# A change to a kernel

A Trainium2 kernel in raw Bass. Each change is traced through the code before it is run; then its result is given, and at the end why.

## The inputs

The reference program's inputs, by name, type and shape:

~~~text
x: float32 [16, 128, 256]
ctx_2048: float32 [16, 128, 256]
mask_BxS2_bk0: bool [16, 128]
L0_xattn_wq: float32 [256, 256]
L0_xattn_bq: float32 [256]
L0_xattn_wkv: float32 [512, 256]
L0_xattn_bkv: float32 [512]
L0_xattn_wp: float32 [256, 256]
L0_xattn_bp: float32 [256]
L0_ffn_attn_norm_w: float32 [256]
L0_ffn_q_w: float32 [2048, 256]
L0_ffn_k_w: float32 [512, 256]
L0_ffn_v_w: float32 [512, 256]
L0_ffn_o_w: float32 [256, 2048]
L0_ffn_q_norm_w: float32 [128]
L0_ffn_k_norm_w: float32 [128]
L0_ffn_ffn_norm_w: float32 [256]
L0_ffn_gate_w: float32 [8, 256]
L0_ffn_wg: float32 [8, 176, 256]
L0_ffn_wu: float32 [8, 176, 256]
L0_ffn_wd: float32 [8, 256, 176]
L1_ffn_w_gate: float32 [1024, 256]
L1_ffn_w_up: float32 [1024, 256]
L1_ffn_w_down: float32 [256, 1024]
L1_ffn_subln_weight: float32 [1024]
L2_xattn_q_w: float32 [256, 256]
L2_xattn_q_b: float32 [256]
L2_xattn_k_w: float32 [256, 256]
L2_xattn_k_b: float32 [256]
L2_xattn_v_w: float32 [256, 256]
L2_xattn_v_b: float32 [256]
L2_xattn_k_img_w: float32 [256, 256]
L2_xattn_k_img_b: float32 [256]
L2_xattn_v_img_w: float32 [256, 256]
L2_xattn_v_img_b: float32 [256]
L2_xattn_o_w: float32 [256, 256]
L2_xattn_o_b: float32 [256]
L2_xattn_norm_q_w: float32 [256]
L2_xattn_norm_k_w: float32 [256]
L2_xattn_norm_k_img_w: float32 [256]
L2_ffn_A: float32 [64, 16, 256]
L2_ffn_B: float32 [64, 256, 16]
L2_ffn_W: float32 [256, 256]
L2_ffn_bias: float32 [256]
L3_xattn_Wq: float32 [256, 256]
L3_xattn_bq: float32 [256]
L3_xattn_Wkv: float32 [256, 512]
L3_xattn_bkv: float32 [512]
L3_xattn_Wp: float32 [256, 256]
L3_xattn_bp: float32 [256]
L3_ffn_gate_w: float32 [8, 256]
L3_ffn_expert_gate: float32 [8, 176, 256]
L3_ffn_expert_up: float32 [8, 176, 256]
L3_ffn_expert_down: float32 [8, 256, 176]
L3_ffn_shared_gate: float32 [352, 256]
L3_ffn_shared_up: float32 [352, 256]
L3_ffn_shared_down: float32 [256, 352]
~~~

## The kernel

This version passes the check below. Parts that the changes do not touch are left out, as marked.

~~~python
import itertools
from contextlib import ExitStack
import concourse.bass as bass
from concourse import mybir
F32 = mybir.dt.float32
BF16 = mybir.dt.bfloat16
F16 = mybir.dt.float16
U16 = mybir.dt.uint16
U8 = mybir.dt.uint8
ALU = mybir.AluOpType
ACT = mybir.ActivationFunctionType
X = mybir.AxisListType.X
RMAX = bass.bass_isa.ReduceOp.max
RADD = bass.bass_isa.ReduceOp.add
P = 128
B = 16
D = 256
# ... lines 18 to 20 left out
E, I, ISH = 8, 176, 352
# ... lines 22 to 24 left out
PAIR = 2
# ... lines 26 to 33 left out
W_BIT = dict(wg=DC * F, wu=DC * F, wd=F // P * D, g=F)
W_XATT2 = dict(wq=DC * D, wk=DC * D, wv=DC * D, wo=DC * D, bq=D, bk=D, bv=D, bo=D, nq=D, nk=D)
W_ARROW = dict(a=DC * AR * RR, b=AR * RR // P * D, w=DC * D, bias=D)
# ... lines 37 to 42 stand in the diff
def part(arena, layout, name):
    names = list(layout)
    at = sum(layout[k] for k in names[:names.index(name)])
    return arena[:, at:at + layout[name]]
# ... lines 47 to 103 left out
def hand_on(sp, k, hand):
    for which, dram in hand["next"]:
        sp.dma_start(k["head"][:, which], pair_of(dram, 0)).then_inc(k["first_loaded"], 16)
# ... lines 107 to 113 stand in the diff
def xatt0(nc, k, x_in, x_out, ctx_T, arena, load_next, hand):
    XR, XB, CR = 4, 9, 4
    with ExitStack() as ctx:
        def sb(name, shape, dt=F32):
            return ctx.enter_context(nc.sbuf_tensor("xatt0_" + name, shape, dt))
        def w(name):
            return part(arena, W_XATT0, name)
# ... lines 121 to 126 left out
        S = k["psum"][:, 0:4, :].rearrange("p g (c m) -> p g c m", c=4)
# ... lines 128 to 134 left out
        YB = k["psum"][:, 7, 0:D]
# ... lines 136 to 182 left out
        def _(sp):
# ... lines 184 to 188 left out
            def load_x(t):
# ... lines 190 to 196 left out
                sp.dma_start(x_tile(t), x_in[t]).then_inc(s[f"x_loaded{t % XR}"], 16)
# ... lines 198 to 219 left out
        def _(pool):
# ... lines 221 to 224 left out
            def keep(t):
                x_ready(pool, t)
                if t >= XB:
                    pool.wait_ge(s["y"], t - XB + 1)
                nc.gpsimd.tensor_tensor(xr[:, t % XB], x_tile(t), w("bp"), ALU.add).then_inc(s["kept"], 1)
# ... lines 230 to 235 left out
            def scale_keys():
                pool.wait_ge(s["columns"], 1)
                wk = w("wk").rearrange("p (c d) -> p c d", c=DC)
                nc.gpsimd.tensor_tensor(wk, wk, col[:, 0].unsqueeze(1).to_broadcast([P, DC, D]), ALU.mult).then_inc(s["keys_scaled"], 1)
# ... lines 240 to 250 left out
        def _(act):
# ... lines 252 to 274 left out
            def exp(t):
                act.wait_ge(s["sT_psum"], t + 1)
                nc.scalar.activation(pT[:, :, 0:2], S[:, :, 0:2], ACT.Exp, scale=HD ** -0.5).then_inc(s["exped"], 1)
            def exp_rest(t):
                nc.scalar.activation(pT[:, :, 2:4], S[:, :, 2:4], ACT.Exp, scale=HD ** -0.5).then_inc(s["exped"], 1)
# ... lines 280 to 314 left out
        def _(dve):
# ... lines 316 to 326 left out
            nc.vector.tensor_copy(wide[:], wsm[:, :, 1:2].to_broadcast([P, 2 * DC, P])).then_inc(s["wide"], 1)
# ... lines 328 to 383 left out
            def output(t):
# ... lines 385 to 389 left out
                nc.vector.tensor_tensor(o[:].rearrange("p (h d) -> p h d", h=NH), OG[:, :, 0:HD],
                                        rd[:].unsqueeze(2).to_broadcast([P, NH, HD]), ALU.mult).then_inc(s["o_norm"], 1)
# ... lines 392 to 399 left out
            def residual(t):
# ... lines 401 to 403 left out
                nc.vector.scalar_tensor_tensor(ys[:, t % 2], YB, osm[:, t % 3, 1:2], col[:, 1], ALU.mult, ALU.mult).then_inc(s["y_scaled"], 1)
# ... lines 405 to 418 left out
        def _(pe):
# ... lines 420 to 432 left out
            def scores(t):
                pe.wait_ge(s["qT"], t + 1)
                if t >= 1:
                    pe.wait_ge(s["exped"], 2 * t)
# ... lines 437 to 460 left out
            def attend(t):
                pe.wait_ge(s["exped"], 2 * t + 2)
# ... lines 463 to 565 left out
def gqa(nc, k, x_in, hid_out, arena, load_next, hand):
# ... lines 567 to 572 left out
    with ExitStack() as ctx:
        def sb(name, shape, dt=F32):
            return ctx.enter_context(nc.sbuf_tensor("gqa_" + name, shape, dt))
# ... lines 576 to 583 left out
        S = BIG.rearrange("p b (c m) -> p b c m", c=4)
# ... lines 585 to 650 left out
        def _(pool):
            def causal_mask():
                nc.gpsimd.memset(cmask[:], 0.0).then_inc(s["mask_made"], 1)
                pool.wait_ge(s["mask_made"], 1)
                nc.gpsimd.affine_select(out=cmask[:], in_=cmask[:], compare_op=ALU.is_ge, fill=NEG, base=0,
                                        pattern=[[-1, P]], channel_multiplier=1).then_inc(s["mask_made"], 1)
# ... lines 657 to 821 left out
        def _(pe):
# ... lines 823 to 877 left out
            def attend(t):
                pe.wait_ge(s["v_copied"], t + 1)
                for b in range(4):
# ... lines 881 to 883 left out
                    else:
                        pe.wait_ge(s["shifted"], t * 4 + b + 1)
# ... lines 886 to 908 left out
def moe(nc, k, layout, x_in, src_in, out, arena, load_next, hand, ternary=None):
# ... lines 910 to 918 left out
    with ExitStack() as ctx:
        def sb(name, shape, dt=F32):
            return ctx.enter_context(nc.sbuf_tensor(("moe0_" if first else "moe3_") + name, shape, dt))
# ... lines 922 to 931 left out
        YB = k["psum"][:, 7, :]
# ... lines 933 to 939 left out
        tok = sb("tok", [P, PAIR, D])
# ... lines 941 to 965 left out
        def _(sp):
            def load_h(i):
                if i == NI - 1:
                    sp.wait_ge(k["last_stored"], hand["last"])
                if i >= 2:
                    if first:
                        sp.wait_ge(s["tok"], i - 1)
                        sp.wait_ge(s["res"], i - 1)
                    else:
                        sp.wait_ge(s["srcT_psum"], i - 1)
                sp.dma_start(h_pair(i), pair_of(src_in, i)).then_inc(s[f"h_loaded{i % 2}"], 16)
            def load_x(i):
                if i >= XR:
                    sp.wait_ge(s["y"], i - XR + 1)
                sp.dma_start(x_pair(i), pair_of(x_in, i)).then_inc(s[f"x_loaded{i % XR}"], 16)
# ... lines 981 to 988 left out
            for i in range(NI + 2):
# ... lines 990 to 995 left out
                if i == 4 and hand["next"]:
                    sp.wait_ge(s["y"], 1)
                    sp.wait_ge(s["tok"], 1)
                    sp.wait_ge(s["res"], 1)
# ... lines 1000 to 1006 left out
        def _(pool):
            nc.gpsimd.iota(index[:, 0], pattern=[[-1, E]], base=E, channel_multiplier=0, allow_small_or_imprecise_dtypes=True)
            nc.gpsimd.iota(index[:, 1], pattern=[[1, E]], base=1, channel_multiplier=0, allow_small_or_imprecise_dtypes=True).then_inc(s["tables"], 1)
            def residual_in(i):
                x_ready(pool, i)
                if first:
                    h_ready(pool, i)
                    nc.gpsimd.tensor_tensor(flat(x_pair(i)), flat(x_pair(i)), flat(h_pair(i)), ALU.add).then_inc(s["res"], 1)
# ... lines 1015 to 1017 left out
            def rstd(i):
                pool.wait_ge(s["var"], i + 1)
                nc.gpsimd.tensor_tensor(sm[:, 1], sm[:, 0], k["neg_half"][:].to_broadcast([P, PAIR]), ALU.pow).then_inc(s["rstd"], 1)
# ... lines 1021 to 1023 left out
            def combine(i, j):
                pool.wait_ge(s["weights"], i + 1)
                pool.wait_ge(s["h_part"], i * SEQ + (j + 1) * NC)
                hv = h[:, i % 2, j].rearrange("p (e i) -> p e i", i=I)
                nc.gpsimd.tensor_tensor(hv, hv, cw[:, i % 2, j].unsqueeze(2).to_broadcast([P, SETS, I]), ALU.mult).then_inc(s["h_done"], 1)
# ... lines 1029 to 1049 left out
        def _(act):
# ... lines 1051 to 1056 left out
            def exp(i):
                act.wait_ge(s["shifted"], i + 1)
                nc.scalar.activation(flat(rt[:, 1]), flat(rt[:, 0]), ACT.Exp).then_inc(s["exped"], 1)
# ... lines 1060 to 1115 left out
        def _(dve):
# ... lines 1117 to 1142 left out
            def norm(i):
# ... lines 1144 to 1151 left out
                last.then_inc(s["tok"], 1)
            def logits(i):
                L = FB[:, 0:PAIR * E].rearrange("p (j e) -> p j e", j=PAIR)
                dve.wait_ge(s["logit_psum"], i + 1)
                nc.vector.tensor_reduce(sm[:, 3], L, X, ALU.max).then_inc(s["lmax"], 1)
                dve.wait_ge(s["lmax"], i + 1)
                nc.vector.tensor_tensor(rt[:, 0], L, sm[:, 3].unsqueeze(2).to_broadcast([P, PAIR, E]), ALU.subtract).then_inc(s["shifted"], 1)
            def route(i):
# ... lines 1160 to 1162 left out
                dve.wait_ge(s["exped"], i + 1)
# ... lines 1164 to 1199 left out
                nc.vector.tensor_tensor(cw[:, i % 2, :, 0:E], rt[:, 9], wide(sm[:, 10]), ALU.mult).then_inc(s["weights"], 1)
# ... lines 1201 to 1208 left out
            def residual(i):
                dve.wait_ge(s["y_psum"], (i + 1) * PAIR)
                if first:
                    dve.wait_ge(s["res"], i + 1)
                if i >= 2:
                    dve.wait_ge(s[f"stored{i % 2}"], i // 2 * 16)
                nc.vector.tensor_tensor(flat(y[:, i % 2]), YB, flat(x_pair(i)), ALU.add).then_inc(s["y"], 1)
# ... lines 1216 to 1265 left out
        def _(pe):
# ... lines 1267 to 1269 left out
            def turn_src(i):
                h_ready(pe, i)
                if i >= 1:
                    pe.wait_ge(s["shifted"], i)
# ... lines 1274 to 1285 left out
            def turn_tok(i):
                pe.wait_ge(s["tok"], i + 1)
                if first and i >= 1:
                    pe.wait_ge(s["shifted"], i)
# ... lines 1290 to 1294 left out
            def logits(i):
# ... lines 1296 to 1299 left out
                last.then_inc(s["logit_psum"], 1)
            def gate_up(i, q):
# ... lines 1302 to 1307 left out
                for bank, wt, sem in ((GB, wg, "g_psum"), (UB, wu, "u_psum")):
# ... lines 1309 to 1332 left out
            for i in range(NI + 2):
# ... lines 1334 to 1336 left out
                for j in range(PAIR):
# ... lines 1338 to 1361 left out
                    if not first and front and j == 0:
                        turn_tok(i)
                    if back:
# ... lines 1365 to 1371 stand in the diff
    WORDS = DC * XI + 2 * D
    STRIDE = B * P
    GROUPS = [(0, 6), (6, 12), (12, B)]
    SHARED_CHUNKS = [(0, P), (P, P), (2 * P, ISH - 2 * P)]
    RR_, YR = 8, 4
    blocks_at = 11
    with ExitStack() as ctx:
        def sb(name, shape, dt=F32):
            return ctx.enter_context(nc.sbuf_tensor("moe3_" + name, shape, dt))
        def w(name):
            return part(arena, W_MOE3, name)
# ... lines 1383 to 1389 stand in the diff
            kept_stored0 kept_stored1 kept_stored2 kept_stored3
            gathered0 gathered1 gathered2 gathered3 first_added y stored0 stored1 stored2 stored3""")
        GB = k["psum"][:, 0, 0:ISH]
# ... lines 1393 to 1404 left out
        YB = k["psum"][:, 7, D:2 * D]
        before = sb("before", [P, P], BF16)
# ... lines 1407 to 1409 left out
        count = sb("count", [P, NB])
        cum = sb("cum", [P, len(GROUPS) + 1, E], BF16)
        xk = sb("xk", [P, B, D])
        ht = sb("ht", [P, 2, PAIR, D])
        srcT = sb("srcT", [P, PAIR, DC, P])
# ... lines 1415 to 1421 stand in the diff
        pick = sb("pick", [P, 2, B, E])
        sel = sb("sel", [P, B, E], BF16)
# ... lines 1424 to 1430 stand in the diff
        bs = sb("bs", [P, 4, NB])
        bi = sb("bi", [P, 2, NB], mybir.dt.int32)
# ... lines 1433 to 1445 stand in the diff
        def flat(t):
            return t.rearrange("p j d -> p (j d)")
        def pair(t, i):
            return t[:, i * PAIR:(i + 1) * PAIR]
# ... lines 1450 to 1459 left out
        def _(sp):
            def load_h(i):
# ... lines 1462 to 1464 left out
                    sp.wait_ge(s["srcT_psum"], i - 1)
                sp.dma_start(h_pair(i), pair_of(src_in, i)).then_inc(s[f"h_loaded{i % 2}"], 16)
            def load_x(r, a, b):
# ... lines 1468 to 1480 stand in the diff
            load_h(1)
            load_x(0, 2, 4)
            load_x(1, 4, 8)
            load_x(2, 8, 16)
            for i in range(2, NI):
# ... lines 1486 to 1499 stand in the diff
        @block.gpsimd
        def _(pool):
            def bias(i):
# ... lines 1503 to 1510 left out
                x = k["head"][:, 0] if i == 0 else pair(xk, i)
                nc.gpsimd.tensor_tensor(pair(xk, i), x, w("bp").unsqueeze(1).to_broadcast([P, PAIR, D]), ALU.add).then_inc(s["biased"], 1)
            def rstd(i):
                pool.wait_ge(s["var"], i + 1)
                nc.gpsimd.tensor_tensor(sm[:, 1], sm[:, 0], k["neg_half"][:].to_broadcast([P, PAIR]), ALU.pow).then_inc(s["rstd"], 1)
            def scatter(g):
# ... lines 1517 to 1534 stand in the diff
            nc.gpsimd.iota(index[:], pattern=[[-1, E]], base=E, channel_multiplier=0, allow_small_or_imprecise_dtypes=True)
            nc.gpsimd.iota(cum[:, 0], pattern=[[B, E]], base=0, channel_multiplier=0, allow_small_or_imprecise_dtypes=True)
            nc.gpsimd.iota(upto[:], pattern=[[1, E], [-1, E]], base=1, channel_multiplier=0, allow_small_or_imprecise_dtypes=True)
            nc.gpsimd.iota(count[:], pattern=[[1, NB]], base=0, channel_multiplier=0, allow_small_or_imprecise_dtypes=True).then_inc(s["tables"], 1)
# ... lines 1539 to 1543 left out
                    bias(i + 1)
                for g in group_after(i - 3):
                    scatter(g)
# ... lines 1547 to 1556 stand in the diff
                act.wait_ge(s["srcT_psum"], i + 1)
                if i >= 1:
                    act.wait_ge(s["p_psum"], i)
                nc.scalar.copy(srcT[:].rearrange("p j c m -> p (j c m)"), SRC).then_inc(s["srcT"], 1)
# ... lines 1561 to 1566 stand in the diff
                nc.scalar.activation(rt[:, 1, a:b], rt[:, 0, a:b], ACT.Exp).then_inc(s["exped"], 1)
            def shared_silu(t):
                act.wait_ge(s["g_psum"], t + 1)
# ... lines 1570 to 1579 left out
            def copy_rows(n):
                act.wait_ge(s["rows_turned"], n + 1)
# ... lines 1582 to 1593 left out
                nc.scalar.copy(bhT[:, n % 2].rearrange("p c m -> p (c m)"), HT).then_inc(s["hidden_copied"], 1)
            for i in range(NI + 1):
                if i < NI:
# ... lines 1597 to 1602 stand in the diff
                        exp(g)
                    if i == NI:
                        shared_silu(i - 1)
# ... lines 1606 to 1609 left out
            for n in range(NB + 2):
                if n < NB:
                    copy_rows(n)
                if 1 <= n <= NB:
# ... lines 1614 to 1620 left out
        def _(dve):
            steps = itertools.count(1)
            def chained(instruction):
                instruction.then_inc(s["route"], 1)
                dve.wait_ge(s["route"], next(steps))
# ... lines 1626 to 1640 left out
            def norm(i):
# ... lines 1642 to 1644 left out
                last.then_inc(s["tok"], 1)
            def keep_logits(i):
                dve.wait_ge(s["logit_psum"], i + 1)
                nc.vector.tensor_copy(pair(rt[:, 5], i), LOGITS).then_inc(s["logit_kept"], 1)
            def shift(g):
                a, b = GROUPS[g]
                dve.wait_ge(s["logit_kept"], b // PAIR)
                nc.vector.tensor_reduce(rs[:, 0, a:b], rt[:, 5, a:b], X, ALU.max).then_inc(s["lmax"], 1)
                dve.wait_ge(s["lmax"], g + 1)
                nc.vector.tensor_tensor(rt[:, 0, a:b], rt[:, 5, a:b], wide(rs[:, 0, a:b], b - a), ALU.subtract).then_inc(s["shifted"], 1)
            def choose(g):
# ... lines 1656 to 1659 left out
                dve.wait_ge(s["exped"], g + 1)
# ... lines 1661 to 1663 left out
                for c in range(2):
                    left = prob if c == 0 else rest
                    chained(nc.vector.tensor_reduce(rs[:, 3 + c, a:b], left, X, ALU.max))
                    chained(nc.vector.tensor_tensor(tied, left, wide(rs[:, 3 + c, a:b], m), ALU.is_equal))
                    chained(nc.vector.tensor_tensor(tied, tied, spots, ALU.mult))
                    chained(nc.vector.tensor_reduce(rs[:, 5, a:b], tied, X, ALU.max))
                    chained(nc.vector.tensor_tensor(pick[:, c, a:b], tied, wide(rs[:, 5, a:b], m), ALU.is_equal))
                    if c == 0:
                        chained(nc.vector.scalar_tensor_tensor(rest, pick[:, 0, a:b], -2.0, prob, ALU.mult, ALU.add))
                nc.vector.tensor_tensor(sel[:, a:b], pick[:, 0, a:b], pick[:, 1, a:b], ALU.add).then_inc(s["chosen"], 1)
                dve.wait_ge(s["chosen"], g + 1)
                chained(nc.vector.tensor_reduce(rs[:, 5, 0:E], sel[:, a:b].rearrange("p t e -> p e t"), X, ALU.add))
# ... lines 1676 to 1682 stand in the diff
                for c in range(2):
                    nc.vector.tensor_tensor(at_e[:, c, a:b], PLACE[:, a:b], pick[:, c, a:b], ALU.mult).then_inc(s["place"], 1)
                dve.wait_ge(s["place"], 3 * g + 2)
                nc.vector.tensor_reduce(at_f[:, :, a:b], at_e[:, :, a:b], X, ALU.add).then_inc(s["place"], 1)
                dve.wait_ge(s["place"], 3 * g + 3)
                nc.vector.tensor_copy(at_i[:, :, a:b], at_f[:, :, a:b]).then_inc(s["placed"], 1)
            def blocks():
                total, near, blocks_e, lead, ends = (be[:, m] for m in range(5))
                eb = [P, NB, E]
                dve.wait_ge(s["rank_psum"], len(GROUPS))
                chained(nc.vector.tensor_scalar(near, TOTAL, 1.0 / P, 0.49609375, ALU.mult, ALU.add))
# ... lines 1694 to 1705 left out
                nc.vector.tensor_copy(bi[:], bs[:, 2:4]).then_inc(s["block_table"], 1)
# ... lines 1707 to 1711 left out
            def residual(t):
                dve.wait_ge(s["shared_y"], t + 1)
                dve.wait_ge(s["tok"], t // PAIR + 1)
                nc.vector.tensor_tensor(xk[:, t], YS, xk[:, t], ALU.add).then_inc(s["residual"], 1)
# ... lines 1716 to 1718 left out
                    dve.wait_ge(s["hidden_turned"], n - 1)
                nc.vector.tensor_tensor(bh[:, n % 2], bsg[:, n % 2], GU[n % 2][:, I:XI], ALU.mult).then_inc(s["block_h"], 1)
            def block_keep(n):
# ... lines 1722 to 1740 stand in the diff
                    shared_product(i - 1)
                stats(i)
                if i >= 2:
                    residual(i - 2)
                    for g in group_after(i - 2):
                        place(g)
# ... lines 1747 to 1785 left out
        def _(pe):
# ... lines 1787 to 1808 left out
            def turn_tok(i):
                pe.wait_ge(s["tok"], i + 1)
                if i >= 1:
                    pe.wait_ge(s["logit_kept"], i)
# ... lines 1813 to 1817 left out
            def logits(i):
# ... lines 1819 to 1823 left out
                last.then_inc(s["logit_psum"], 1)
            def rank(g):
                a, b = GROUPS[g]
                pe.wait_ge(s["chosen"], g + 1)
                if g >= 1:
                    pe.wait_ge(s["place"], 3 * g - 1)
                if g >= 1:
                    pe.wait_ge(s["counted"], g)
# ... lines 1832 to 1840 left out
                last.then_inc(s["rank_psum"], 1)
# ... lines 1842 to 1856 left out
            def shared_down(t):
# ... lines 1858 to 1860 left out
                if t == blocks_at:
                    pe.wait_ge(s["block_kept"], NB)
# ... lines 1863 to 1865 left out
            def turn_rows(n):
                pe.wait_ge(s[f"rows_loaded{n % RR_}"], (n // RR_ + 1) * 16)
# ... lines 1868 to 1871 left out
                last.then_inc(s["rows_turned"], 1)
# ... lines 1873 to 1886 left out
            def block_down(n, at):
                pe.wait_ge(s["hidden_copied"], n + 1)
                if n >= 1:
                    pe.wait_ge(s["block_kept"], n)
# ... lines 1891 to 1924 left out
            pe.wait_ge(s["block_table"], 1)
            place = {}
# ... lines 1927 to 1943 left out
def xatt2(nc, k, x_in, x_out, ctx_T, arena, load_next, hand):
    XR, XB, CR = 4, 10, 5
    with ExitStack() as ctx:
        def sb(name, shape, dt=F32):
            return ctx.enter_context(nc.sbuf_tensor("xatt2_" + name, shape, dt))
# ... lines 1949 to 1954 left out
        S = k["psum"][:, 0:4, :].rearrange("p g (c m) -> p g c m", c=4)
# ... lines 1956 to 1960 left out
        YB = k["psum"][:, 7, 0:D]
# ... lines 1962 to 1998 left out
        def _(sp):
# ... lines 2000 to 2004 left out
            def load_x(t):
# ... lines 2006 to 2012 left out
                sp.dma_start(x_tile(t), x_in[t]).then_inc(s[f"x_loaded{t % XR}"], 16)
# ... lines 2014 to 2040 left out
        def _(pool):
# ... lines 2042 to 2044 left out
            def keep(t):
                pool.wait_ge(s["normed"], t + 1)
                x_ready(pool, t)
                if t >= XB:
                    pool.wait_ge(s["y"], t - XB + 1)
                nc.gpsimd.tensor_tensor(xr[:, t % XB], x_tile(t), w("bo"), ALU.add).then_inc(s["kept"], 1)
# ... lines 2051 to 2055 left out
            def rms(t):
                pool.wait_ge(s["ms_eps"], t + 1)
                nc.gpsimd.tensor_tensor(sm[:, t % 2, 6:8], sm[:, t % 2, 4:6], k["neg_half"][:].to_broadcast([P, 2]), ALU.pow).then_inc(s["rms"], 1)
# ... lines 2059 to 2066 left out
        def _(act):
# ... lines 2068 to 2090 left out
            def exp(t):
                act.wait_ge(s["sT_psum"], t + 1)
                for h in range(2):
                    c = slice(2 * h, 2 * h + 2)
                    nc.scalar.activation(pT[:, :, c], S[:, :, c], ACT.Exp, scale=HD ** -0.5).then_inc(s["exped"], 1)
# ... lines 2096 to 2110 left out
        def _(dve):
# ... lines 2112 to 2159 left out
            def output(t):
# ... lines 2161 to 2165 left out
                nc.vector.tensor_tensor(o[:].rearrange("p (h d) -> p h d", h=NH), OG[:, :, 0:HD],
                                        rd[:].unsqueeze(2).to_broadcast([P, NH, HD]), ALU.mult).then_inc(s["o_norm"], 1)
            def residual(t):
# ... lines 2169 to 2172 left out
                nc.vector.tensor_tensor(y[:, t % 2], YB, xr[:, t % XB], ALU.add).then_inc(s["y"], 1)
# ... lines 2174 to 2184 left out
        def _(pe):
# ... lines 2186 to 2188 left out
            def scores(t):
                pe.wait_ge(s["qT"], t + 1)
                if t >= 1:
                    pe.wait_ge(s["exped"], 2 * t)
# ... lines 2193 to 2215 left out
            def attend(t):
                pe.wait_ge(s["exped"], 2 * t + 2)
# ... lines 2218 to 2317 left out
def arrow(nc, k, x_in, x_out, arena, load_next, hand):
# ... lines 2319 to 2321 left out
    with ExitStack() as ctx:
        def sb(name, shape, dt=F32):
            return ctx.enter_context(nc.sbuf_tensor("arrow_" + name, shape, dt))
# ... lines 2325 to 2332 left out
        YB = k["psum"][:, 6, 0:D]
# ... lines 2334 to 2395 left out
        def _(pool):
# ... lines 2397 to 2401 left out
            def keep(t):
                x_ready(pool, t)
                if t >= XB:
                    pool.wait_ge(s["y"], t - XB + 1)
                nc.gpsimd.tensor_tensor(xb[:, t % XB], x_tile(t), w("bias"), ALU.add).then_inc(s["biased"], 1)
# ... lines 2407 to 2446 left out
        def _(dve):
# ... lines 2448 to 2465 left out
            def route(t):
# ... lines 2467 to 2486 left out
                nc.vector.tensor_scalar(nr[:, j, 5], sel, 1.0 / TOP, None, ALU.mult).then_inc(s["route"], 1)
# ... lines 2488 to 2509 left out
        def _(pe):
            a, wt = (w(m).rearrange("p (c o) -> p c o", c=DC) for m in ("a", "w"))
# ... lines 2512 to 2551 left out
def qkv3(nc, k, x_in, ctx_T, qT_out, steps, KT, V, v_step, arena, load_next, hand, qT, qt):
    W3 = 3 * 32
    XR, CR = 4, 4
    with ExitStack() as ctx:
        def sb(name, shape, dt=F32):
            return ctx.enter_context(nc.sbuf_tensor("qkv3_" + name, shape, dt))
# ... lines 2558 to 2832 left out
def attend3(nc, k, qT_in, steps, out, KT, V, v_step, arena, load_next, hand, qt):
# ... lines 2834 to 2842 left out
    with ExitStack() as ctx:
        def sb(name, shape, dt=F32):
            return ctx.enter_context(nc.sbuf_tensor("attend3_" + name, shape, dt))
# ... lines 2846 to 2849 left out
        S = k["psum"][:, 0:4, :].rearrange("p (u b) c -> p u (b c)", b=2)
# ... lines 2851 to 2949 left out
        def _(dve):
# ... lines 2951 to 2959 left out
            def row_steps(t):
                j = t % 2
                dve.wait_ge(s["exped"], (t + 1) * UN)
# ... lines 2963 to 2965 left out
            def scale_rows(t):
# ... lines 2967 to 2971 left out
                nc.vector.tensor_tensor(o[:, j].rearrange("p (h d) -> p h d", d=HD), O.rearrange("p (h d) -> p h d", d=HD),
                                        tot[:, j, 1].unsqueeze(2).to_broadcast([P, NH, HD]), ALU.mult).then_inc(s["scaled"], 1)
# ... lines 2974 to 2990 left out
        def _(pe):
# ... lines 2992 to 3004 left out
            def turn(u):
                rank = turned_ahead[u]
                pe.wait_ge(s["exped"], u + 1)
# ... lines 3008 to 3041 left out
def mask_bit(nc, k, x_in, x_out, ctx_T, ctx_rows, masks, arena, load_next, hand, ternary):
# ... lines 3043 to 3047 left out
    with ExitStack() as ctx:
        def sb(name, shape, dt=F32):
            return ctx.enter_context(nc.sbuf_tensor("mbit_" + name, shape, dt))
# ... lines 3051 to 3063 left out
        YB = k["psum"][:, 7, :].rearrange("p (j d) -> p j d", j=PAIR)
# ... lines 3065 to 3103 left out
        def _(sp):
            def load(i):
                if i >= XR:
                    sp.wait_ge(s["x2"], i - XR + 1)
                pair = slice(i * PAIR, (i + 1) * PAIR)
                if i == NI - 1:
                    sp.wait_ge(k["last_stored"], hand["last"])
                if i >= 1:
                    sp.dma_start(xt[:, i % XR], pair_of(x_in, i)).then_inc(s[f"x_loaded{i % XR}"], 16)
                sp.dma_start(ct[:, i % XR], ctx_T[pair].rearrange("t p c m -> p t c m")).then_inc(s[f"t_loaded{i % XR}"], 16)
                sp.dma_start(cr[:, i % XR], ctx_rows[pair].rearrange("t p d -> p t d")).then_inc(s[f"c_loaded{i % XR}"], 16)
# ... lines 3115 to 3134 left out
        def _(pool):
            nc.gpsimd.memset(ones[:], 1.0).then_inc(s["constants"], 1)
            def x_rstd(i):
                pool.wait_ge(s["x_var"], i + 1)
                nc.gpsimd.tensor_tensor(xs[:, i % 2, 1], xs[:, i % 2, 0], k["neg_half"][:].to_broadcast([P, PAIR]), ALU.pow).then_inc(s["x_rstd"], 1)
            def rstd(i):
                pool.wait_ge(s["var"], i + 1)
                nc.gpsimd.tensor_tensor(bs[:, i % 3, 1], bs[:, i % 3, 0], k["neg_half"][:].to_broadcast([P, PAIR]), ALU.pow).then_inc(s["rstd"], 1)
            def rstd2(i):
                pool.wait_ge(s["var2"], i + 1)
                nc.gpsimd.tensor_tensor(bs[:, i % 3, 12], bs[:, i % 3, 11], k["neg_half"][:].to_broadcast([P, PAIR]), ALU.pow).then_inc(s["rstd2"], 1)
# ... lines 3146 to 3159 left out
        def _(act):
# ... lines 3161 to 3169 left out
            def exp(i):
                act.wait_ge(s["bias"], i + 1)
                for j in range(PAIR):
                    nc.scalar.activation(pr[:, j], SM[:, 0, j], ACT.Exp, bias=xs[:, i % 2, 3, j:j + 1], scale=D ** -0.5,
                                         accum_out=xs[:, i % 2, 4, j:j + 1]).then_inc(s["exped"], 1)
# ... lines 3175 to 3216 left out
        def _(dve):
# ... lines 3218 to 3240 left out
            def readout(i):
                r = xs[:, i % 2]
                dve.wait_ge(s["exped"], (i + 1) * PAIR)
# ... lines 3244 to 3347 left out
        def _(pe):
# ... lines 3349 to 3413 left out
            def turn_p(i):
                pe.wait_ge(s["exped"], (i + 1) * PAIR)
# ... lines 3416 to 3446 left out
                at(turn_b, i)
                at(turn_x, i + 1)
def build(nc, x, ctx_T, out, packs):
# ... lines 3450 to 3456 stand in the diff
        loaded = ctx.enter_context(nc.semaphore("first_weights"))
        size = [max(words(v) for v in (W_XATT0, W_MOE0, W_XATT2, W_QKV3)),
                max(words(v) for v in (W_GQA, W_BIT, W_ARROW, W_MOE3))]
        arena = [ctx.enter_context(nc.sbuf_tensor(f"arena{i}", [P, size[i]], F32)) for i in range(2)]
        psum = ctx.enter_context(nc.psum_tensor("psum", [P, 8, 512], F32))
        ident = ctx.enter_context(nc.sbuf_tensor("ident", [P, P], F32))
        ident_b = ctx.enter_context(nc.sbuf_tensor("ident_b", [P, P], BF16))
        neg_half = ctx.enter_context(nc.sbuf_tensor("neg_half", [P, 1], F32))
        scratch = ctx.enter_context(nc.sbuf_tensor("scratch", [P, 32], F32))
        head = ctx.enter_context(nc.sbuf_tensor("head", [P, 2, PAIR, D], F32))
# ... lines 3467 to 3473 stand in the diff
                 rows_cleared=rows_cleared, held=[])
        def loader(name, layout, a):
            def start(sp, sem):
                sp.dma_start(arena[a][:, 0:words(layout)], packs[name]).then_inc(sem, 16)
# ... lines 3478 to 3481 left out
        with nc.Block() as block:
            @block.sync
            def _(sp):
                for step in loader("xatt0", W_XATT0, 0):
                    step(sp, loaded)
                hand_on(sp, k, dict(next=[(0, x["x"])]))
# ... lines 3488 to 3494 stand in the diff
                for m in (ident, ident_b):
                    nc.gpsimd.affine_select(out=m[:], in_=m[:], compare_op=ALU.not_equal, fill=1.0, base=0,
                                            pattern=[[-1, P]], channel_multiplier=1).then_inc(ready, 1)
        def hand(n, first, last, *following):
            return dict(side=n % 2, first=first * 16, last=last * 16, next=following)
        x0, x1 = (0, res[0]), (0, res[1])
        xatt0(nc, k, x["x"], res[0], ctx_T, arena[0], loader("gqa", W_GQA, 1), hand(0, 1, 0, x0))
        gqa(nc, k, res[0], hid, arena[1], loader("moe0", W_MOE0, 0), hand(1, 2, 2, x0, (1, hid)))
        with ExitStack() as kept:
            ternary = dict(ws=kept.enter_context(nc.sbuf_tensor("ternary_steps", [P, 5, 3], F32)),
                           wb=kept.enter_context(nc.sbuf_tensor("ternary_weights", [P, 3, DC * F], BF16)),
                           minus_magic=kept.enter_context(nc.sbuf_tensor("minus_magic", [P, 1], F32)),
                           w=[part(arena[1], W_BIT, n) for n in ("wg", "wu", "wd")])
            moe(nc, k, W_MOE0, res[0], hid, res[1], arena[0], loader("bit", W_BIT, 1), hand(2, 4, 4, x1), ternary)
            mask_bit(nc, k, res[1], res[0], ctx_T, x["ctx"], x["mask"], arena[1], loader("xatt2", W_XATT2, 0), hand(3, 5, 5, x0), ternary)
        xatt2(nc, k, res[0], res[1], ctx_T, arena[0], loader("arrow", W_ARROW, 1), hand(4, 6, 6, x1))
        arrow(nc, k, res[1], res[0], arena[1], loader("qkv3", W_QKV3, 0), hand(5, 7, 8, x0))
        with ExitStack() as kept:
            KT = kept.enter_context(nc.sbuf_tensor("keys_turned", [96, B, NH // 2, P], BF16))
            V = kept.enter_context(nc.sbuf_tensor("values", [P, B, D], F16))
            v_step = kept.enter_context(nc.sbuf_tensor("values_step", [P, D], F32))
            steps = kept.enter_context(nc.sbuf_tensor("queries_step", [P, B, NH], F32))
            q_rows = kept.enter_context(nc.sbuf_tensor("queries_rows", [96, 2, NH * P // 2], F32))
# ... lines 3518 to 3524 stand in the diff
    import numpy as np
    import concourse.bacc as bacc
# ... lines 3527 to 3591 left out
    ctx = g("ctx_2048")
# ... lines 3593 to 3607 left out
~~~

## The check

Each version is built for the chip and then run in the instruction-level simulator with its race detector on. The run must end, and the outputs must be finite and agree with the reference within bounds. A version can fail by a data race, a semaphore race, a deadlock, NaN or inf, wrong values, a read of memory that it has not written, or a refusal by the build. The simulator fills memory that was never written with NaN and refuses most reads of bytes that still belong to an earlier tile.

## Change 1, to the kernel above

~~~diff
--- before.py
+++ after.py
@@ -37,6 +37,8 @@
 W_QKV3 = dict(wq=DC * D, wk=DC * D, wv=DC * D, bq=D, bk=D, bv=D)
 XW = DC * 2 * I + 2 * D
 ROWS_SPREAD = (E * B + E) * P
+RW = D + 2
+TAKEN = 2 * B * P
 W_MOE3 = dict(wp=DC * D, bp=D, gate=DC * E, sgu=DC * 2 * ISH, sd=3 * D, ex=E * XW)
 def words(layout):
     return sum(layout.values())
@@ -107,7 +109,7 @@
 def clear_rows(sp, k, i):
     n = ROWS_SPREAD // (B + 1)
     rows = k["spread"][i * n:(i + 1) * n].rearrange("(r p) d -> p r d", p=P)
-    sp.dma_start(rows, k["zeros"][:].unsqueeze(1).to_broadcast([P, n // P, D])).then_inc(k["rows_cleared"], 16)
+    sp.dma_start(rows, k["zeros"][:].unsqueeze(1).to_broadcast([P, n // P, RW])).then_inc(k["rows_cleared"], 16)
 def keep_busy(nc, k, bank, n):
     for _ in range(n):
         nc.tensor.matmul(k["psum"][:, bank, :], k["ident_b"][:], k["ident_b"][:].unsqueeze(1).to_broadcast([P, 4, P]), start=True, stop=True)
@@ -1365,7 +1367,7 @@
                         down(i - 2, j)
                     if mid and not first and j == 1:
                         gate_up(i - 1, j * NC + 3)
-def mixture3(nc, k, x_in, src_in, out, spread, arena, hand):
+def mixture3(nc, k, x_in, src_in, out, spread, taken, arena, spare, hand):
     NB = B * P * 2 // P + E - 1
     XI = 2 * I
     CH = I // 2
@@ -1383,7 +1385,7 @@
         s = semaphores(nc, k, "moe3_", """
             tables bounds x_loaded0 x_loaded1 x_loaded2 h_loaded0 h_loaded1
             biased srcT_psum srcT p_psum summed stats mean var rstd tok tokT_psum tokT
-            logit_psum logit_kept lmax shifted exped route chosen counted rank_psum place placed block_table
+            logit_psum logit_kept weights lmax shifted exped route chosen counted rank_psum place placed copied block_table
             scattered g_psum silu shared_h turned_shared shared_hT shared_y residual
             rows_loaded0 rows_loaded1 rows_loaded2 rows_loaded3 rows_loaded4 rows_loaded5 rows_loaded6 rows_loaded7 rows_turned rows_copied
             block_gu block_silu block_h hidden_turned hidden_copied block_y block_kept
@@ -1415,7 +1417,8 @@
         st = sb("st", [P, PAIR, 6])
         mv = sb("mv", [P, PAIR, 2])
         sm = sb("sm", [P, 2, PAIR])
-        tok = sb("tok", [P, B, D])
+        rowed = sb("rowed", [P, B, 2, RW])
+        tok = rowed[:, :, 0, 0:D]
         tokT = sb("tokT", [P, B, DC, P])
         rt = sb("rt", [P, 6, B, E])
         rs = sb("rs", [P, 8, B])
@@ -1424,7 +1427,7 @@
         at_e = sb("at_e", [P, 2, B, E])
         at_f = sb("at_f", [P, 2, B])
         at_i = sb("at_i", [P, 2, B], mybir.dt.int32)
-        wt = sb("wt", [P, 2, B])
+        wt = rowed[:, :, :, D + 1].rearrange("p t c -> p c t")
         be = sb("be", [P, 6, E])
         bm = sb("bm", [P, E, E])
         bc = sb("bc", [P, NB, E])
@@ -1433,13 +1436,13 @@
         sg = sb("sg", [P, ISH])
         hs = sb("hs", [P, ISH])
         hsT = sb("hsT", [P, 3, P])
-        rows = sb("rows", [P, RR_, D])
+        rows = sb("rows", [P, RR_, RW])
         rowsT = sb("rowsT", [P, 2, DC, P])
         bsg = sb("bsg", [P, 2, I])
         bh = sb("bh", [P, 2, I])
         bhT = sb("bhT", [CH, 2, 2, P])
         yk = sb("yk", [P, YR, D])
-        yg = sb("yg", [P, 4, 2, D])
+        yg = spare[:, 0:8 * D].rearrange("p (t c d) -> p t c d", t=4, c=2)
         acc = sb("acc", [P, 2, D])
         y = k["y"][:, hand["side"]].rearrange("p (t d) -> p t d", d=D)
         block = ctx.enter_context(nc.Block())
@@ -1468,13 +1471,14 @@
                 sp.dma_start(xk[:, a:b], x_in[a:b].rearrange("t p d -> p t d")).then_inc(s[f"x_loaded{r}"], 16)
             def load_rows(n):
                 if n >= RR_:
-                    sp.wait_ge(s["rows_turned"], n - RR_ + 1)
+                    sp.wait_ge(s[f"kept_stored{n % YR}"], (n - RR_) // YR * 16 + 16)
                 at = sp.value_load(bi[0:1, 1, n:n + 1], min_val=0, max_val=ROWS_SPREAD - P)
                 sp.dma_start(rows[:, n % RR_], spread[bass.ds(at, P)]).then_inc(s[f"rows_loaded{n % RR_}"], 16)
-                return at
-            def keep(n, at):
-                sp.wait_ge(s["block_kept"], n + 1)
-                sp.dma_start(spread[bass.ds(at, P)], yk[:, n % YR]).then_inc(s[f"kept_stored{n % YR}"], 16)
+            def collect(t):
+                if t >= 4:
+                    sp.wait_ge(s["y"], t - 3)
+                both = taken[0:TAKEN].rearrange("(c t p) d -> t p c d", c=2, p=P)
+                sp.dma_start(yg[:, t % 4], both[t]).then_inc(s[f"gathered{t % 4}"], 16)
             def store(t):
                 sp.wait_ge(s["y"], t + 1)
                 sp.dma_start(out[t], y[:, t % 4]).then_inc(s[f"stored{t % 4}"], 16)
@@ -1486,14 +1490,15 @@
                 load_h(i)
             sp.wait_ge(s["block_table"], 1)
             sp.wait_ge(s["scattered"], 2 * B * 16)
-            place = {}
-            for n in range(RR_):
-                place[n] = load_rows(n)
             for n in range(NB):
-                if n + RR_ < NB:
-                    place[n + RR_] = load_rows(n + RR_)
-                keep(n, place[n])
+                load_rows(n)
+            for r in range(YR):
+                sp.wait_ge(s[f"kept_stored{r}"], (NB - r + YR - 1) // YR * 16)
+            for t in range(4):
+                collect(t)
             for t in range(B):
+                if t + 4 < B:
+                    collect(t + 4)
                 store(t)
             for r in range(4):
                 sp.wait_ge(s[f"stored{r}"], B // 4 * 16)
@@ -1517,18 +1522,18 @@
                 if g == 0:
                     pool.wait_ge(k["rows_cleared"], (B + 1) * 16)
                 pool.wait_ge(s["placed"], g + 1)
+                pool.wait_ge(s["weights"], g + 1)
                 for t in range(*GROUPS[g]):
-                    pool.wait_ge(s["tok"], t // PAIR + 1)
+                    pool.wait_ge(s["copied"], t // PAIR + 1)
                     for c in range(2):
                         nc.gpsimd.indirect_dma_start(out=spread[:, :], out_offset=bass.IndirectOffsetOnAxis(ap=at_i[:, c, t:t + 1], axis=0),
-                                                     in_=tok[:, t], in_offset=None).then_inc(s["scattered"], 16)
-            def gather(t):
-                if t >= 4:
-                    pool.wait_ge(s["y"], t - 3)
-                for c in range(2):
-                    nc.gpsimd.indirect_dma_start(out=yg[:, t % 4, c], out_offset=None, in_=spread[:, :],
-                                                 in_offset=bass.IndirectOffsetOnAxis(ap=at_i[:, c, t:t + 1], axis=0)).then_inc(s[f"gathered{t % 4}"], 16)
+                                                     in_=rowed[:, t, c], in_offset=None).then_inc(s["scattered"], 16)
+            def send_back(n):
+                pool.wait_ge(s["block_kept"], n + 1)
+                nc.gpsimd.indirect_dma_start(out=taken[:, :], out_offset=bass.IndirectOffsetOnAxis(ap=rows[:, n % RR_, D:D + 1].bitcast(mybir.dt.int32), axis=0),
+                                             in_=yk[:, n % YR], in_offset=None).then_inc(s[f"kept_stored{n % YR}"], 16)
             bias(0)
+            nc.gpsimd.iota(rowed[:, :, :, D].bitcast(mybir.dt.int32), pattern=[[P, B], [B * P, 2]], base=0, channel_multiplier=1)
             nc.gpsimd.memset(every[:], 1.0).then_inc(s["bounds"], 1)
             pool.wait_ge(s["bounds"], 1)
             nc.gpsimd.affine_select(out=before[:], in_=every[:], compare_op=ALU.is_gt, fill=0.0, base=0, pattern=[[1, P]], channel_multiplier=-1)
@@ -1547,10 +1552,8 @@
             for i in range(NI - 3, NI):
                 for g in group_after(i):
                     scatter(g)
-            for r in range(4):
-                pool.wait_ge(s[f"kept_stored{r}"], (NB - r + YR - 1) // YR * 16)
-            for t in range(B):
-                gather(t)
+            for n in range(NB):
+                send_back(n)
         @block.scalar
         def _(act):
             def turned_src(i):
@@ -1561,6 +1564,9 @@
             def turned_tok(i):
                 act.wait_ge(s["tokT_psum"], i + 1)
                 nc.scalar.copy(pair(tokT, i).rearrange("p j c m -> p (j c m)"), TOK).then_inc(s["tokT"], 1)
+            def second_rows(i):
+                act.wait_ge(s["tok"], i + 1)
+                nc.scalar.copy(pair(rowed, i)[:, :, 1, 0:D], pair(rowed, i)[:, :, 0, 0:D]).then_inc(s["copied"], 1)
             def exp(g):
                 a, b = GROUPS[g]
                 act.wait_ge(s["shifted"], g + 1)
@@ -1597,6 +1603,7 @@
                     turned_src(i)
                 if i >= 1:
                     turned_tok(i - 1)
+                    second_rows(i - 1)
                     if i < NI:
                         shared_silu(i - 1)
                     for g in group_after(i - 1):
@@ -1676,7 +1683,7 @@
                 nc.vector.tensor_tensor(cum[:, g + 1], cum[:, g], rs[:, 5, 0:E], ALU.add).then_inc(s["counted"], 1)
                 chained(nc.vector.scalar_tensor_tensor(rs[:, 6, a:b], rs[:, 3, a:b], 1e-20, rs[:, 4, a:b], ALU.add, ALU.add))
                 chained(nc.vector.reciprocal(rs[:, 7, a:b], rs[:, 6, a:b]))
-                chained(nc.vector.tensor_tensor(wt[:, :, a:b], rs[:, 3:5, a:b], rs[:, 7, a:b].unsqueeze(1).to_broadcast([P, 2, m]), ALU.mult))
+                nc.vector.tensor_tensor(wt[:, :, a:b], rs[:, 3:5, a:b], rs[:, 7, a:b].unsqueeze(1).to_broadcast([P, 2, m]), ALU.mult).then_inc(s["weights"], 1)
             def place(g):
                 a, b = GROUPS[g]
                 dve.wait_ge(s["rank_psum"], g + 1)
@@ -1722,19 +1729,19 @@
                 dve.wait_ge(s["block_y"], n + 1)
                 if n >= YR:
                     dve.wait_ge(s[f"kept_stored{n % YR}"], n // YR * 16)
-                nc.vector.tensor_copy(yk[:, n % YR], YB).then_inc(s["block_kept"], 1)
+                nc.vector.tensor_scalar(yk[:, n % YR], YB, rows[:, n % RR_, D + 1:RW], None, ALU.mult).then_inc(s["block_kept"], 1)
             def combine(ts):
                 for t in ts:
-                    dve.wait_ge(s[f"gathered{t % 4}"], (t // 4 + 1) * 32)
+                    dve.wait_ge(s[f"gathered{t % 4}"], (t // 4 + 1) * 16)
                     dve.wait_ge(s["residual"], t + 1)
                     if t >= 2:
                         dve.wait_ge(s["y"], t - 1)
-                    nc.vector.scalar_tensor_tensor(acc[:, t % 2], yg[:, t % 4, 0], wt[:, 0, t:t + 1], xk[:, t], ALU.mult, ALU.add).then_inc(s["first_added"], 1)
+                    nc.vector.tensor_tensor(acc[:, t % 2], yg[:, t % 4, 0], xk[:, t], ALU.add).then_inc(s["first_added"], 1)
                 for t in ts:
                     dve.wait_ge(s["first_added"], t + 1)
                     if t >= 4:
                         dve.wait_ge(s[f"stored{t % 4}"], t // 4 * 16)
-                    nc.vector.scalar_tensor_tensor(y[:, t % 4], yg[:, t % 4, 1], wt[:, 1, t:t + 1], acc[:, t % 2], ALU.mult, ALU.add).then_inc(s["y"], 1)
+                    nc.vector.tensor_tensor(y[:, t % 4], yg[:, t % 4, 1], acc[:, t % 2], ALU.add).then_inc(s["y"], 1)
             dve.wait_ge(s["tables"], 1)
             for i in range(NI):
                 if i >= 1:
@@ -3450,7 +3457,8 @@
     res = [nc.dram_tensor(f"residual{i}", [B, P, D], F32, kind="Internal").ap() for i in range(2)]
     hid = nc.dram_tensor("hidden", [B, P, D], F32, kind="Internal").ap()
     att = nc.dram_tensor("attended", [B, P, D], F32, kind="Internal").ap()
-    spread = nc.dram_tensor("spread_rows", [ROWS_SPREAD, D], F32, kind="Internal").ap()
+    spread = nc.dram_tensor("spread_rows", [ROWS_SPREAD, RW], F32, kind="Internal").ap()
+    taken = nc.dram_tensor("expert_rows", [TAKEN + P, D], F32, kind="Internal").ap()
     qT = nc.dram_tensor("queries_turned", [B, 96, NH * P], BF16, kind="Internal").ap()
     with ExitStack() as ctx:
         ready = ctx.enter_context(nc.semaphore("constants_ready"))
@@ -3467,7 +3475,7 @@
         ys = ctx.enter_context(nc.sbuf_tensor("stored_rows", [P, 2, 2 * PAIR * D], F32))
         first_loaded = ctx.enter_context(nc.semaphore("first_loaded"))
         last_stored = ctx.enter_context(nc.semaphore("last_stored"))
-        zeros = ctx.enter_context(nc.sbuf_tensor("zeros", [P, D], F32))
+        zeros = ctx.enter_context(nc.sbuf_tensor("zeros", [P, RW], F32))
         rows_cleared = ctx.enter_context(nc.semaphore("rows_cleared"))
         k = dict(scratch=scratch, ready=ready, psum=psum, ident=ident, ident_b=ident_b, neg_half=neg_half,
                  head=head, y=ys, first_loaded=first_loaded, last_stored=last_stored, zeros=zeros, spread=spread,
@@ -3488,7 +3496,9 @@
             @block.gpsimd
             def _(pool):
                 nc.gpsimd.memset(neg_half[:], -0.5)
-                nc.gpsimd.memset(zeros[:], 0.0)
+                nc.gpsimd.memset(zeros[:, 0:D], 0.0)
+                nc.gpsimd.iota(zeros[:, D:D + 1].bitcast(mybir.dt.int32), pattern=[[0, 1]], base=TAKEN, channel_multiplier=1)
+                nc.gpsimd.memset(zeros[:, D + 1:RW], 0.0)
                 nc.gpsimd.memset(ident[:], 0.0)
                 nc.gpsimd.memset(ident_b[:], 0.0).then_inc(ready, 1)
                 pool.wait_ge(ready, 1)
@@ -3518,7 +3528,7 @@
             q_ahead = kept.enter_context(nc.sbuf_tensor("queries_ahead", [96, 2, NH * P], BF16))
             qkv3(nc, k, res[0], ctx_T, qT, steps, KT, V, v_step, arena[0], nothing, hand(6, 8, 10), q_rows, q_ahead)
             attend3(nc, k, qT, steps, att, KT, V, v_step, arena[0], loader("moe3", W_MOE3, 1), hand(7, 10, 12, x0, (1, att)), q_ahead)
-        mixture3(nc, k, res[0], att, out, spread, arena[1], hand(8, 12, 14))
+        mixture3(nc, k, res[0], att, out, spread, taken, arena[1], arena[0], hand(8, 12, 14))
         end_program(nc, k)
 _NAMES = ["xatt0", "gqa", "moe0", "bit", "xatt2", "arrow", "qkv3", "moe3"]
 def kernel(**inputs):
~~~

### Trace

1. The hunks in order.
 - New constants are `RW = D + 2` = 258 and `TAKEN = 2*B*P` = 4096.
 - `clear_rows` writes RW-wide rows.
 - `mixture3` gains `taken` and `spare`, and the semaphores `weights` and `copied`.
 - `tok` becomes the view `rowed[:, :, 0, 0:D]`, and `wt` becomes column D+1 of `rowed` [P,16,2,258].
 - `rows` widens to [P,8,258], and `yg` moves into `spare[:, 0:2048]`.
 - SP: `load_rows` waits on `kept_stored`, `keep` goes, `collect` arrives.
 - Pool: `scatter` sends `rowed[:, t, c]`, `gather` goes, `send_back` arrives, and an iota fills column D.
 - ACT: `second_rows`.
 - DVE: the `wt` product increments `weights`, `block_keep` multiplies by the row weight, and `combine` only adds.
 - `build`: `spread` gets RW columns, `taken` is [4224, 256], and `zeros` gets an int column.

2. Who fills the index column? `iota(rowed[:, :, :, D]..., pattern=[[P, B], [B * P, 2]], channel_multiplier=1)` gives 128t + 2048c + p, and its shape [P,16,2] fits the pattern. It carries no increment, but `memset(every[:], 1.0).then_inc(s["bounds"], 1)` follows and Pool waits for `bounds`. Each Q7 core takes its instructions in order, and the memset completes only when all eight cores are done, so the iota is complete before any scatter is issued. `zeros` column D gets 4096 + p, ahead of the `ident_b` memset that increments `ready`. The `ready` increment stays last in that group.

3. Cleared rows: n = 17408 / 17 = 1024, so r = 8, and row r*128+p takes zeros[p]. A block starting at a multiple of 128 therefore sees the spare index 4096+p on its empty rows, unique within one DMA. The largest index is 4223, inside the 4224 rows of `taken`. An empty row has weight 0 and data 0, so its product is finite.

4. Are all parts of a scattered row ready? Columns 0:D for c=0 come from norm (`tok`). Those for c=1 come from `second_rows(i)`, which waits `tok` >= i+1 and increments `copied`. ACT calls it for i-1 with i = 1..8, giving 8 increments. Scatter of t=0 waits `copied` >= 1 and t=15 waits >= 8. Column D+1 is covered by `weights` >= g+1. Removing the direct `tok` wait is harmless, since `copied` implies it.

5. The `wt` product leaves `chained`, so DVE no longer waits for it. Its sources `rs[:, 3:5, a:b]` and `rs[:, 7, a:b]` belong to group slices (0:6, 6:12, 12:16) that the next group's tile writes do not touch, and nothing printed on DVE reads `wt` afterwards. The `rs[:, 5, 0:E]` line uses another row. The `steps` counter advances only in `chained`, so `route` counts stay matched.

6. Is `rows` slot reuse safe without `rows_turned`? Load n=8 (slot 0) waits kept_stored0 >= 0//4*16+16 = 16, so send_back(0) is done. n=12 (slot 4) waits >= 32, blocks 0 and 4. n=38 (slot 6) waits kept_stored2 >= 30//4*16+16 = 128, blocks 2..30, eight DMAs. send_back(m) follows `block_kept` m+1, which follows `block_y`, hence the transpose of the same rows. So PE's read, DVE's weight read and the DMA's offset read all precede the overwrite.

7. Can two DMAs in flight fill one `kept_stored`? DVE's `kept_stored{n%YR} >= n//YR*16` holds block 4's copy until send_back(0) is complete, and send_back(4) waits for that copy. One per semaphore is in flight. The final counts for 39 blocks are 10, 10, 10, 9: (39+3)//4=10, (38+3)//4=10, 40//4=10, 39//4=9.

8. Cycle check: SP starts with loads 0..7, PE can finish block 0, DVE keeps it, and Pool sends it back after its scatters. Then load 8 is released. A cycle would need PE to turn rows eight ahead of `block_down`; the full PE order is left out, but `rowsT` has two slots, which limits the lead. Pool no longer has gathers.

9. Operands in `block_keep`: `YB` in PSUM, output SBUF fp32, scalar `rows[:, n % RR_, D + 1:RW]` is [P,1] fp32. Only one tensor input is in PSUM. PE waited `rows_loaded` before the chain that leads to `block_y`, so that scalar is landed. Offsets `rows[..., D:D+1].bitcast(int32)` are [P,1], and DMA copies preserved their bits.

10. `collect(t)`: "(c t p) d -> t p c d" reads row 2048c+128t+p, exactly the index of step 2. Each token places two rows, so all 4096 are written. SP waits on all four `kept_stored` totals first. One DMA gives 16, and `combine` waits (t//4+1)*16: t=0 16, t=7 32, t=15 64. Reuse at t=4 waits `y` >= 1, at t=15 `y` >= 12. In the loop, collect(4) and store(0) both need `y` >= 1, which tiles 0..3 provide.

11. The product moves from `combine` to `block_keep`. The sum xk + w0*y0 + w1*y1 stays the same apart from rounding.

12. `spare` is arena[0]. The previous stage's loader targets arena 1, and the arena[0] users are finished in an earlier block. `W_XATT0` is left out, but `W_XATT2` alone gives at least 4*512+6*256 = 3584 words, above 2048.

13. Space: `rowed` 33024 bytes replaces `tok` 16384 and `wt` 128; `yg` frees 8192; `rows` adds 64 and `zeros` 8. Net growth is 8392 bytes. `W_MOE0` and several tiles are left out, so the total cannot be formed; this stays a risk.

14. Does anything overlap in `taken`? Real rows are unique. Empty rows are not unique between blocks: send_back(n) and send_back(n+1) can both write 4096+p, and Pool waits only for `block_kept` between them. The Trainium skill's DMA page says one queue does not order two writes. The rows from 4096 on are never collected, so no value depends on the winner. Whether the detector reports overlapping rows of indirect writes is unsettled. The older scatters also issued unordered indirect DMAs into `spread[:, :]`, so a whole-tensor comparison without exemption would have flagged them. A row-exact one could flag the spare rows.

15. Other sharing in `rowed`: iota, norm, ACT's copy and DVE's weights use disjoint columns D, 0:D of c=0, 0:D of c=1, and D+1. No byte is shared without order. Unseen lines that flatten `tok` might no longer merge; the printed ones slice it per tile or pair.

16. Weighing: counts, indices and slot reuse close. The riskiest new access is the reuse of `rows` by `load_rows`, closed by the `kept_stored` wait of step 6. The remaining doubts are the unread spare rows written by several DMAs and the unformed space total. A pass is the more likely forecast, with a data race next.

Verdict before the run: it passes the check (chance of passing: 69 in 100).

### Result

The version failed with a data race.

~~~text
RaceCondition: Single-core race (core 0)
WRITE(expert_rows) without proper synchronization with prior op WRITE(expert_rows) that updates moe3_kept_stored0 to 160, but this WRITE only waited on moe3_kept_stored0 >= 144 since its last clear or decrement (16 increments before that are not counted). Both are SDMA packets (numbered per (queue, engine) ring, over the whole run, in the order their producers registered them): prior is packet #68 on SWDGE queue 0 (qPoolDynamic) engine 8; current is packet #69 on SWDGE queue 0 (qPoolDynamic) engine 8: same ring (engine 8), but no packet from #68 up to (not including) #69 carries DMB or WB, and [cut]
Prior Instruction I-33385 :  PL DMACopy out=[dt.float32@expert_rows_set:[[256, 4224], [1, 256]]] in=[dt.float32@moe3_yk_set:[[1024, 128], [1, 256]], dt.int32@moe3_rows_set+1288:[[2064, 128], [1, 1]], R[Pool_last_index_33383]] queue=qPoolDynamic mode=Copy oob_is_err=True cce_op=AluOpType.bypass single_packet=False ant_dge_precooked=False  update:S[moe3_kept_stored0]+=16
Current Instruction I-33389 :  PL DMACopy out=[dt.float32@expert_rows_set:[[256, 4224], [1, 256]]] in=[dt.float32@moe3_yk_set+256:[[1024, 128], [1, 256]], dt.int32@moe3_rows_set+1546:[[2064, 128], [1, 1]], R[Pool_last_index_33387]] queue=qPoolDynamic mode=Copy oob_is_err=True cce_op=AluOpType.bypass single_packet=False ant_dge_precooked=False  update:S[moe3_kept_stored1]+=16
~~~

## Trying a fix

Step 14 found it. The message pairs send_back(36), whose `moe3_kept_stored0` reaches 160, with send_back(37) on `moe3_kept_stored1`: Pool knew only 144 when both wrote `expert_rows`' spare rows. The new index 4096+p repeats per block, so each transfer must wait for its predecessor.

~~~diff
--- before.py
+++ after.py
@@ -1530,4 +1530,6 @@
                                                      in_=rowed[:, t, c], in_offset=None).then_inc(s["scattered"], 16)
             def send_back(n):
+                if n >= 1:
+                    pool.wait_ge(s[f"kept_stored{(n - 1) % YR}"], ((n - 1) // YR + 1) * 16)
                 pool.wait_ge(s["block_kept"], n + 1)
                 nc.gpsimd.indirect_dma_start(out=taken[:, :], out_offset=bass.IndirectOffsetOnAxis(ap=rows[:, n % RR_, D:D + 1].bitcast(mybir.dt.int32), axis=0),
~~~

For n=37 the added wait is `kept_stored0` >= 160, exactly the missing count; for n=1 it is 16. Chained over 39 blocks, no two indirect writes to `taken` are in flight together. The wait names only DMAs that Pool has already issued, so it adds no cycle. No space or total changes. A fault hidden in `collect` or `combine`, which come later, is the remaining risk and a modest one. Chance of passing: 86 in 100.

The patched version passed the check.

The run confirms that the added wait clears the race and that `collect` and `combine` pass; the patched version was not run on a chip. The message prints all of `expert_rows`, not the rows hit; since the real rows are unique, only spare rows can coincide. The patch cures the fault for the check but adds more order than needed: blocks without a common spare row wait too, and the overlap of transfers is given up. "must wait" is too strong: spare indices that differ between blocks that may be in flight together, with more rows in `taken`, would also serve (not tried).

## Why change 1 failed

For the check, writes to the same DRAM rows need an order between them, such as a completion wait, even on one ring: by the Trainium skill's page on DMA, a later write there is not ordered after an earlier one. Before the change, `keep` stored each block at its own `at` in `spread`, likely distinct. On a chip this looks harmless (no chip run): `collect` reads only `taken[0:TAKEN]`, whose rows are unique.

On a chip. Only the checker objects to this; by the code and the pages no harm to the result on a chip follows (not run).

The trace in hindsight. Step 14 reached the exact pair: "send_back(n) and send_back(n+1) can both write 4096+p, and Pool waits only for `block_kept` between them". It then left the race "unsettled" and step 16 ranked it below a pass. Step 16 also named the reuse of `rows` as the riskiest new access, though the writes to `taken` were. Its doubt was whether the detector reports overlapping rows of indirect writes, and it gave weight to the spare rows being unread. The check counts two unordered writes of the same DRAM rows, whether they are read later or not.

Its own evidence pointed the other way. The older scatters into `spread[:, :]` were equally unordered yet passed, with distinct rows; that fits a comparison by rows touched, under which repeated spare rows collide.

Step 3 stopped at "unique within one DMA" and did not ask about the next DMA. The count 39*128 - 4096 = 896, which is seven uses of each spare row on average if the blocks cover all real rows, would have shown how often they repeat. Step 7's counts are right, and they show order only at a distance of four or more: block n waits for block n-4, not for n-1.

Step 13's space doubt is settled by the patched version, which has the same tiles and was built.

To carry over. When padding rows of several DMAs are sent to a shared dump area, check that the DMAs are ordered by a completion wait or that the dump rows differ between them, since the race check objects even if nobody reads those rows.
